# A change to a kernel

A Trainium2 kernel in raw Bass for eight cores. Each change is traced through the code before it is run; then its result is given, and at the end why.

## The inputs

From the reference program:

~~~python
kernel_name = 'mk_prb_d1_jaxref_2048_5a4065'
def setup_inputs(seed: int = 0):
    np.random.seed(seed)
    _w = jnp.asarray
    def _L0_attn_setup():
        import jax, jax.numpy as jnp
        import numpy as np
        NUM_HEADS = 16
        LN_EPS = 1e-05
        def _rope(x):
            S, D = (x.shape[-2], x.shape[-1])
            rot = D // 2
            inv_freq = 1.0 / 10000.0 ** (jnp.arange(0, rot, 2, dtype=jnp.float32) / rot)
            ang = jnp.arange(S, dtype=jnp.float32)[:, None] * inv_freq[None, :]
            ang = jnp.repeat(ang, 2, axis=-1)
            cos, sin = (jnp.cos(ang), jnp.sin(ang))
            xr, xp = (x[..., :rot], x[..., rot:])
            x1, x2 = (xr[..., 0::2], xr[..., 1::2])
            rot_half = jnp.stack((-x2, x1), axis=-1).reshape(xr.shape)
            xr = xr * cos + rot_half * sin
            return jnp.concatenate([xr, xp], axis=-1)
        key = jax.random.key(seed)
        k1, k2, k3 = jax.random.split(key, 3)
        B, S, D = (4, 2048, 2048)
        X = jax.random.normal(k1, (B, S, D), dtype=jnp.float32)
        ln_w = jnp.ones((D,), dtype=jnp.float32)
        ln_b = jnp.zeros((D,), dtype=jnp.float32)
        W_in = jax.random.normal(k2, (D, 3 * D), dtype=jnp.float32) * 0.02
        W_out = jax.random.normal(k3, (D, D), dtype=jnp.float32) * 0.02
        return {'X': X, 'ln_w': ln_w, 'ln_b': ln_b, 'W_in': W_in, 'W_out': W_out}
    _L0_attn_in = _L0_attn_setup()
    def _L0_ffn_setup():
        import jax, jax.numpy as jnp
        import numpy as np
        ZERO_POINT = 128.0
        def _dequant(wq, scale):
            return (wq.astype(jnp.float32) - ZERO_POINT) * scale[:, None]
        key = jax.random.key(seed)
        ks = jax.random.split(key, 7)
        H, I = (2048, 8192)
        B, S = (2, 2048)
        hidden_state = jax.random.normal(ks[0], (B, S, H), dtype=jnp.float32)
        gate_w = jax.random.randint(ks[1], (I, H), 0, 256, dtype=jnp.int32)
        up_w = jax.random.randint(ks[2], (I, H), 0, 256, dtype=jnp.int32)
        down_w = jax.random.randint(ks[3], (H, I), 0, 256, dtype=jnp.int32)
        gate_scale = jax.random.uniform(ks[4], (I,), dtype=jnp.float32) * 0.02
        up_scale = jax.random.uniform(ks[5], (I,), dtype=jnp.float32) * 0.02
        down_scale = jax.random.uniform(ks[6], (H,), dtype=jnp.float32) * 0.02
        return {'hidden_state': hidden_state, 'gate_w': gate_w, 'gate_scale': gate_scale, 'up_w': up_w, 'up_scale': up_scale, 'down_w': down_w, 'down_scale': down_scale}
    _L0_ffn_in = _L0_ffn_setup()
    _d = {
        "L0_attn_X": _L0_attn_in["X"],
        "L0_attn_ln_w": _L0_attn_in["ln_w"],
        "L0_attn_ln_b": _L0_attn_in["ln_b"],
        "L0_attn_W_in": _L0_attn_in["W_in"],
        "L0_attn_W_out": _L0_attn_in["W_out"],
        "L0_ffn_gate_w": _L0_ffn_in["gate_w"],
        "L0_ffn_gate_scale": _L0_ffn_in["gate_scale"],
        "L0_ffn_up_w": _L0_ffn_in["up_w"],
        "L0_ffn_up_scale": _L0_ffn_in["up_scale"],
        "L0_ffn_down_w": _L0_ffn_in["down_w"],
        "L0_ffn_down_scale": _L0_ffn_in["down_scale"],
    }
    _x0 = _d["L0_attn_X"]
    _d["L0_attn_X"] = jax.random.normal(jax.random.fold_in(jax.random.key(seed), 1), (4, 2048, 2048), dtype=_x0.dtype)
    del _x0
    return _d
~~~

## The kernel

This version passes the check below. Parts that the changes do not touch are left out, as marked.

~~~python
import math
from contextlib import ExitStack
import numpy as np
import ml_dtypes
import concourse.bass as bass
import concourse.mybir as mybir
from concourse.bass_utils import run_bass_kernel_spmd
F32 = mybir.dt.float32
BF16 = mybir.dt.bfloat16
AF = mybir.ActivationFunctionType
ALU = mybir.AluOpType
AX = mybir.AxisListType
BF = ml_dtypes.bfloat16
B, S, D, NH, DH, II = 4, 2048, 2048, 16, 128, 8192
ND = D // 128
NT = S // 128
NTO = 8
NI = II // 128
NJ = 64
SCALE = 1.0 / math.sqrt(DH)
EPS = 1e-5
# ... lines 22 to 49 left out
FILL = [[] for _ in range(64)]
_ORDER = ([(_k, _h) for _k in (0, 1) for _h in range(12)] + [(_k, _h) for _k in (0, 1) for _h in (12, 13)]
          + [(_k, _h) for _k in range(2, 8) for _h in range(14)])
for _i, _item in enumerate(_ORDER):
    FILL[2 + _i * 61 // len(_ORDER)].append(_item)
LATE = [8, 9, 10, 11, 0, 12, 1, 2, 13, 3, 4, 14, 5, 6, 15, 7] + list(range(16, 32))
WHOLE = [sum(_t >= 8 for _t in LATE[:_i + 1]) for _i in range(32)]
BEGUN = [_i + 1 - WHOLE[_i] for _i in range(32)]
PRODUCTS = [(1, 4), (3, 0), (0, 3), (4, 2), (2, 1), (5, 5), (6, 6)]
CASTS = [[[] for _ in range(64)] for _ in range(7)]
for _g in range(7):
    for _q in range(8):
        CASTS[_g][1 + 2 * _q].append(("w", 24 * (_g + 1) + 16 + _q))
        if _g < 6:
            CASTS[_g][17 + 2 * _q].append(("w", 24 * (_g + 2) + _q))
            CASTS[_g][41 + 2 * _q].append(("w", 24 * (_g + 2) + 8 + _q))
    for _q in range(10 if _g < 6 else 4):
        CASTS[_g][44 + 2 * _q].append(("o", 10 * _g + _q))
PARTS = [("w", _n) for _n in range(40)] + [_part for _steps in CASTS for _step in _steps for _part in _step]
RING = {_part: _i for _i, _part in enumerate(PARTS)}
# ... lines 70 to 72 left out
COMING = list(range(13)) + [15, 13, 14]
ORD = [COMING.index(_t) for _t in range(16)]
BY_SCALAR, BY_POOL = [(3, 4), (5, 5), (7, 7), (7, 8)], [(0, 1), (3, 3), (4, 5), (8, 8)]
LAST = [3, 3, 3, 2]
BY_VECTOR = [(1, 3, 5, 7), (0, 1, 3, 5, 7, 9, 11, 13), (1, 4, 7, 10, 13), (1, 4, 7, 10, 13)]
# ... lines 78 to 83 stand in the diff
        d = {}
        def din(name, shape, dtype):
            d[name] = nc.dram_tensor(name, shape, dtype, kind="ExternalInput").ap()
        din("xb", [S, D], F32)
        din("wip", [24, 128, 4096], F32)
# ... lines 89 to 95 stand in the diff
        din("lnbc", [128, ND], F32)
        din("gscp", [128, NI], F32)
        din("uscp", [128, NI], F32)
        din("dsp", [4, 128, 512], F32)
        din("idf", [128, 128], F32)
        d["out"] = nc.dram_tensor("out", [NTO * 128, D], F32, kind="ExternalOutput").ap()
        d["xns"] = nc.dram_tensor("xns", [1024, D], BF16, kind="Internal").ap()
        d["accs"] = nc.dram_tensor("accs", [NTO * 128, D], F32, kind="Internal").ap()
        d["wobs"] = nc.dram_tensor("wobs", [4, 128, 8192], BF16, kind="Internal").ap()
        d["hs"] = nc.dram_tensor("hs", [14, 128, 2048], BF16, kind="Internal").ap()
        d["ctxs"] = nc.dram_tensor("ctxs", [NH, 128, 1024], BF16, kind="Internal").ap()
        self.d = d
        def at(name, shape, dtype, offset):
            return nc.alloc_sbuf_tensor_at(name, shape, dtype, offset=offset)
# ... lines 110 to 114 left out
        self.nmr = at("nmr_sb", [128, NT], F32, c + 2880)
        self.r1p = at("r1p", [128, NT], F32, c + 2944)
# ... lines 117 to 157 left out
        self.xt = [at(f"xt{t}", [128, D], F32, o) for t, o in enumerate(xt_at)]
        self.y = [at(f"y{i}", [128, D], BF16, o) for i, o in enumerate((124672, 202496, 218880, 222976))]
        self.ctxf = at("ctxf", [128, NH * 1024], BF16, a)
        self.early = [at(f"early{i}", [128, 512], F32, a + 32768 + 2048 * i) for i in range(8)]
        wob_at = [145152, a + 49152, 87808, 145152]
        self.wob = [at(f"wob{i}", [128, 8192], BF16, o) for i, o in enumerate(wob_at)]
        self.xst = [at(f"xst{i}", [128, 512], F32, (161536, 136960)[i // 4] + 2048 * (i % 4)) for i in range(8)]
        self.hres = [at(f"hres{i}", [128, 2048], BF16, a + 4096 * i) for i in range(16)]
        self.wc = [at(f"wc{i}", [128, 7168], BF16, 87808 + 14336 * i) for i in range(2)]
        self.wr = [at(f"wr{i}", [128, 4096], BF16, 116480 + 8192 * i) for i in range(2)]
        self.sg = [at(f"sg{i}", [128, 2048], F32, 132864 + 8192 * i) for i in range(2)]
        self.su = at("su", [128, 2048], F32, 149248)
        self.sd = at("sd", [128, 512], F32, 157440)
        self.scg = at("scg", [128, 512], F32, 159488)
        self.sf = at("sf", [128, 512], F32, 227072)
        self.hring = [at(f"hring{i}", [128, 2048], BF16, 161536 + 4096 * i) for i in range(2)]
        self.bc = [at(f"bc{i}", [128, 8, 512], BF16, 169728 + 8192 * k) for i, k in enumerate((0, 6, 2, 3, 4, 5, 1))]
# ... lines 175 to 184 stand in the diff
        self.pst = b[2:6]
        self.psc = b[2:4]
        self.pcx = b[4:6]
        self.pm2 = b[6]
        self.pmi = b[7]
        self.po = b[0:4]
        sem = lambda name: st.enter_context(nc.semaphore(name))
# ... lines 192 to 198 left out
        self.s_vself = sem("s_vself")
# ... lines 200 to 241 left out
        self.s_r1p = sem("s_r1p")
# ... lines 243 to 247 left out
        self.s_pr = sem("s_pr")
        self.s_m = sem("s_m")
        self.s_sn = sem("s_sn")
        self.s_c = sem("s_c")
        self.s_f = sem("s_f")
# ... lines 253 to 268 stand in the diff
        return 28 * p + PLACE[p][tile] + 1
    def sync(self, e):
        d = self.d
        self.load_x(e, 0)
        for i, (name, dst) in enumerate([("lnwc", self.lnw), ("lnbc", self.lnb), ("idf", self.idf)]):
            e.dma_start(out=dst[:, :], in_=d[name][:, :]).then_inc(self.s_const[i], 16)
# ... lines 275 to 319 left out
        for i, (name, dst) in enumerate([("gscp", self.gsc), ("uscp", self.usc)]):
            e.dma_start(out=dst[:, :], in_=d[name][:, :]).then_inc(self.s_const[3 + i], 16)
# ... lines 322 to 359 left out
        self.load_job(e, 0)
        e.wait_ge(self.s_bc, 5)
        self.load_job(e, 1)
        e.wait_ge(self.s_po, 16)
        self.load_wob(e, 3)
        for j in range(2, NJ):
# ... lines 366 to 392 stand in the diff
        for q in range(8):
            self.load_wpart(e, 8 * j + q)
    def load_wpart(self, e, n):
        self.load_part(e, ("w", n))
    def load_part(self, e, part):
        i, (kind, n) = RING[part], part
        if i >= 4:
            before = PARTS[i - 4]
            if before[0] == "w":
                e.wait_ge(self.s_wc, before[1] + 1)
            else:
                self.store_part(e, before)
        src = (self.d["wip"][n // 8, :, n % 8 * 512:(n % 8 + 1) * 512] if kind == "w"
               else self.d["wop"][n // 16, :, n % 16 * 512:(n % 16 + 1) * 512])
        e.dma_start(out=self.wf32[i % 4][:, :], in_=src).then_inc(self.s_wl[i % 4], 16)
# ... lines 408 to 412 left out
    def load_turns(self, e, t):
        for name, dst in (("cosp", self.cos), ("sinp", self.sin)):
            e.dma_start(out=dst[:, t * 512:(t + 1) * 512], in_=self.d[name][:, t * 512:(t + 1) * 512]
# ... lines 416 to 432 left out
    def load_rows(self, e, dst, f, t):
        e.dma_start_transpose(out=dst[:, :, :],
                              in_=self.d["xns"][t * 512:(t + 1) * 512, f * 1024:(f + 1) * 1024]
                              ).then_inc(self.s_xl, 16)
    def load_wob(self, e, fg):
        for q in range(2):
            e.wait_ge(self.s_ws[q], 16 * 8 * (fg + 1))
        e.dma_start(out=self.wob[fg][:, :], in_=self.d["wobs"][fg, :, :]).then_inc(self.s_wob[fg], 16)
# ... lines 441 to 456 stand in the diff
        self.out_tensor(e)
        self.gate_tensor(e)
        self.down_tensor(e)
    def first_tensor(self, e):
        e.wait_ge(self.s_const[2], 16)
        e.wait_ge(self.s_bs, 2)
        for _ in range(40):
# ... lines 464 to 643 left out
    def out_tensor(self, e):
# ... lines 645 to 656 left out
        for i in range(4, 32):
# ... lines 658 to 663 left out
            first = 14 if LATE[i] < 8 else 0
            for h in range(first, NH):
                self.outproj(e, i, h, first)
    def outproj(self, e, i, h, first):
        fg, tb = LATE[i] // NTO, LATE[i] % NTO
        m = e.matmul(self.po[i % 4][:, :], self.ctxf[:, h * 1024 + tb * 128:h * 1024 + (tb + 1) * 128],
                     self.wob[fg][:, h * 512:(h + 1) * 512], start=(h == first), stop=(h == NH - 1))
        if h == NH - 1:
            m.then_inc(self.s_po, 1)
    def gate_tensor(self, e):
        e.wait_ge(self.s_bc, 5)
        for j in range(NJ):
            e.wait_ge(self.s_pr, j + 1)
            for i, (w, b) in enumerate(PRODUCTS):
                n = 7 * j + i
                if n >= 8:
                    self.taken_tensor(e, n - 8)
                elif n < 4:
                    e.wait_ge(self.s_poe, WHOLE[28 + n])
                for c in range(8):
                    m = e.matmul(self.bank[n % 8][:, :], self.wc[j % 2][:, w * 1024 + c * 128:w * 1024 + (c + 1) * 128],
                                 self.bc[b][:, c, :], start=(c == 0), stop=(c == 7))
                m.then_inc(self.s_m, 1)
    def taken_tensor(self, e, n):
        j, i = n // 7, n % 7
        if i in (0, 2, 5, 6):
            e.wait_ge(self.s_sn, 4 * j + {0: 1, 2: 2, 5: 3, 6: 4}[i])
# ... lines 691 to 722 stand in the diff
    def vector(self, e):
        for dst, val in ((self.halves, 0.0), (self.ones_f, 1.0), (self.eps_c, EPS),
                         (self.eps2_c, EPS * EPS)):
            e.memset(dst[:, :], val).then_inc(self.s_vconst, 1)
# ... lines 727 to 735 left out
    def first_vector(self, e):
# ... lines 737 to 746 left out
        e.tensor_scalar(self.xt[7][:, :], self.xt[7][:, :], self.ngm[:, 7:8], self.sc[:, 7:8], ALU.add, ALU.mult
# ... lines 748 to 782 left out
    def stats_vector(self, e, t):
# ... lines 784 to 793 left out
        e.tensor_scalar(self.ngm[:, t:t + 1], self.mv[:, t, 0:1], -1.0, None, ALU.mult).then_inc(self.s_ng, 1)
    def odd_vector(self, e, k, cs):
        for c in cs:
            n = 16 * k + c
            e.wait_ge(self.s_tr, n + 1)
            e.tensor_scalar(self.xn2[k][:, c * 512:(c + 1) * 512], self.pst[n % 4][:, :], self.lnw[:, c:c + 1],
                            self.lnb[:, c:c + 1], ALU.mult, ALU.add).then_inc(self.s_td, 1)
    def turn_vector(self, e, p, r):
# ... lines 802 to 812 left out
        dst, size = (self.q2[p % 2], 1024) if kind[0] == "Q" else (self.k2[p % 2], 2048)
# ... lines 814 to 826 left out
    def bound_vector(self, e, p):
# ... lines 828 to 830 left out
        e.wait_ge(self.s_vself, self.nv)
        self.vmark(e.tensor_add(self.qm[:, :], self.qm[:, :], self.km[:, :]))
        e.wait_ge(self.s_vself, self.nv)
# ... lines 834 to 862 left out
    def sum_vector(self, e, u, part):
# ... lines 864 to 874 left out
        if part == 2:
            e.wait_ge(self.s_sm, 3 * u + 3)
            self.vmark(e.tensor_add(t[:, 0:1024], t[:, 0:1024], t[:, 1024:2048]))
            e.wait_ge(self.s_vself, self.nv)
# ... lines 879 to 881 left out
    def scale_vector(self, e, u):
# ... lines 883 to 889 left out
        if g < 7:
            if g >= 2:
                e.wait_ge(self.s_cd[h % 2], 16 * (g - 1))
            dst, o = self.ctx[g % 2], h % 2 * 1024 + qg * 512
        else:
            dst, o = self.ctxf, h * 1024 + qg * 512
        e.tensor_mul(dst[:, o:o + 512], self.pcx[u % 2][:, :], self.rb[:, :]).then_inc(self.s_cx, 1)
    def out_vector(self, e):
# ... lines 898 to 907 left out
        e.tensor_scalar(self.r1p[:, 0:NTO], self.rstd[:, 0:NTO], 1.0, None, ALU.add)
        e.tensor_mul(self.nmr[:, 0:NTO], self.ngm[:, 0:NTO], self.rstd[:, 0:NTO]).then_inc(self.s_r1p, 1)
        e.wait_ge(self.s_po, 24)
        self.prep_first(e, 0)
        self.prep_second(e, 0)
    def rows_of_products(self, e, lo, hi):
        e.wait_ge(self.s_xl, 64)
        x1t, x2u, x1u, x2t = self.bc[0], self.bc[1], self.x1u, self.x2t
        for dst, one, two, op in ((2, x1t, x2u, ALU.add), (3, x1u, x2u, ALU.subtract), (4, x2t, x1t, ALU.subtract),
                                  (5, x1t, x1u, ALU.add), (6, x2t, x2u, ALU.add))[lo:hi]:
            e.tensor_tensor(self.bc[dst][:, :, :], one[:, :, :], two[:, :, :], op).then_inc(self.s_bc, 1)
# ... lines 919 to 934 stand in the diff
        e.tensor_add(wc[:, 2048:4096], wr[:, 0:2048], wc[:, 0:2048])
    def prep_second(self, e, j):
        wr, wc = self.wr[j % 2], self.wc[j % 2]
        e.tensor_add(wc[:, 4096:5120], wc[:, 0:1024], wc[:, 1024:2048])
        e.tensor_tensor(wc[:, 5120:6144], wr[:, 1024:2048], wc[:, 0:1024], ALU.subtract)
        e.tensor_tensor(wc[:, 6144:7168], wr[:, 0:1024], wc[:, 1024:2048], ALU.subtract).then_inc(self.s_pr, 1)
    def gate_vector(self, e):
        for j in range(NJ):
            p = j // 2
# ... lines 944 to 950 stand in the diff
                e.wait_ge(self.s_h, 2 * p if j % 2 else 2 * p - 2)
            e.tensor_add(c2t, b[:, :], self.sd[:, :]).then_inc(self.s_c, 1)
            if j + 1 < NJ:
                self.prep_second(e, j + 1)
            e.wait_ge(self.s_sn, 4 * j + 2)
            e.wait_ge(self.s_m, 7 * j + 4)
            e.tensor_add(c2u, a[:, :], self.scg[:, :]).then_inc(self.s_c, 1)
            e.tensor_add(c1t, a[:, :], self.sd[:, :]).then_inc(self.s_c, 1)
            e.wait_ge(self.s_c, 6 * j + 2)
            e.tensor_tensor(c2u, c2u, b[:, :], ALU.subtract).then_inc(self.s_c, 1)
            e.wait_ge(self.s_m, 7 * j + 5)
# ... lines 962 to 995 stand in the diff
    def scalar(self, e):
        self.first_scalar(e)
        self.attn_scalar(e)
# ... lines 999 to 1056 left out
    def scale_scalar(self, e, t):
        e.wait_ge(self.s_mv, ORD[t] + 1)
        self.amark(e.activation(self.lnv[:, t:t + 1], self.mv[:, t:t + 1, 1], AF.Ln, bias=self.eps2_c[:, :],
                                scale=1.0 + EPS))
        e.wait_ge(self.s_aself, self.na)
        e.activation(self.sc[:, t:t + 1], self.lnv[:, t:t + 1], AF.Exp, scale=-0.5).then_inc(self.s_sc, 1)
    def row_scalar(self, e, t, size):
# ... lines 1064 to 1067 left out
        e.activation(self.xt[t][:, 0:size], self.xt[t][:, 0:size], AF.Identity, bias=self.nm[:, t:t + 1],
                     scale=self.sc[:, t:t + 1]).then_inc(self.s_xha, 1)
    def dev_scalar(self, e, k):
# ... lines 1071 to 1074 left out
        e.activation(self.rstd[:, lo:hi], self.ln2[:, lo:hi], AF.Exp, scale=-0.5).then_inc(self.s_rs, 1)
    def chunks_scalar(self, e, k, cs):
        for c in cs:
            n = 16 * k + c
            e.wait_ge(self.s_tr, n + 1)
            e.activation(self.xn2[k][:, c * 512:(c + 1) * 512], self.pst[n % 4][:, :], AF.Identity,
                         bias=self.lnb[:, c:c + 1], scale=self.lnw[:, c:c + 1]).then_inc(self.s_te, 1)
    def made_scalar(self, e, kind, t):
        self.evict_scalar(e, 0, PLACE[0][kind, t])
    def evict_scalar(self, e, p, i):
        kind, t = TILES[p][i]
        n = 28 * p + i
        src = self.pj[n % 2]
        e.wait_ge(self.s_pj, n + 1)
        if kind == "V":
            if p >= 2:
                e.wait_ge(self.s_av, 64 * (p - 1))
            e.activation(self.v2[p % 2][:, t * 256:(t + 1) * 256], src[:, 0:256], AF.Copy).then_inc(self.s_ev, 1)
        elif kind[1] == "R":
# ... lines 1094 to 1099 left out
            e.activation(self.rraw[r % 2][:, :], src[:, :], AF.Copy).then_inc(self.s_ev, 1)
        else:
            dst, size = (self.q2[p % 2], 1024) if kind[0] == "Q" else (self.k2[p % 2], 2048)
# ... lines 1103 to 1105 left out
            e.activation(dst[0:64, size + t * 512:size + t * 512 + 512], src[64:128, :], AF.Copy).then_inc(self.s_ev, 1)
    def attn_scalar(self, e):
        for n in range(64 * 8):
# ... lines 1109 to 1117 left out
            e.activation(self.ebig[:, kb * 512:kb * 512 + 512], self.psc[n % 2][:, :], AF.Exp,
                         bias=self.biasc[g % 2][:, hh:hh + 1], scale=SCALE).then_inc(self.s_ex, 1)
# ... lines 1120 to 1123 left out
            else:
                for k, h in FILL[s]:
                    if h == 13:
                        e.wait_ge(self.s_pf, k + 1)
                        e.activation(self.early[k][:, :], self.po[k % 2][:, :], AF.Copy).then_inc(self.s_pp, 1)
    def out_scalar(self, e):
        for i in range(32):
            t, fg = LATE[i] % NTO, LATE[i] // NTO
            dst = self.d["accs"][t * 128:(t + 1) * 128, fg * 512:(fg + 1) * 512]
            if fg == 0:
                e.wait_ge(self.s_poa, BEGUN[i])
                e.dma_start(out=dst, in_=self.early[t][:, :]).then_inc(self.s_ae, 16)
            else:
# ... lines 1137 to 1140 left out
                e.activation(self.xst[n % 8][:, :], self.po[i % 4][:, :], AF.Copy).then_inc(self.s_poe, 1)
                e.wait_ge(self.s_poe, n + 1)
                e.dma_start(out=dst, in_=self.xst[n % 8][:, :]).then_inc(self.s_as[n % 8], 16)
    def gate_scalar(self, e):
# ... lines 1145 to 1149 left out
        for j in range(NJ):
# ... lines 1151 to 1153 left out
            e.wait_ge(self.s_m, 7 * j + 1)
            if j:
                e.wait_ge(self.s_c, 6 * (j - 1) + 3)
            e.activation(self.sd[:, :], d[:, :], AF.Copy).then_inc(self.s_sn, 1)
            if j:
                self.finish_scalar(e, j - 1, 0)
            e.wait_ge(self.s_m, 7 * j + 3)
            if j:
                e.wait_ge(self.s_ad, 2 * j)
            e.activation(self.scg[:, :], c[:, :], AF.Copy).then_inc(self.s_sn, 1)
            self.finish_scalar(e, j, 2)
            self.finish_scalar(e, j, 1)
            e.wait_ge(self.s_m, 7 * j + 6)
            if j:
                e.wait_ge(self.s_ad, 2 * j - 1)
            e.activation(self.sf[:, :], f[:, :], AF.Copy).then_inc(self.s_sn, 1)
            e.wait_ge(self.s_m, 7 * j + 7)
            e.activation(self.scg[:, :], g[:, :], AF.Copy).then_inc(self.s_sn, 1)
        self.finish_scalar(e, NJ - 1, 3)
        self.finish_scalar(e, NJ - 1, 0)
    def finish_scalar(self, e, j, t):
        p, up = j // 2, j % 2
        dst = (self.su if up else self.sg[p % 2])[:, t * 512:(t + 1) * 512]
        if t in (1, 2):
            e.wait_ge(self.s_c, 6 * j + (5 if t == 1 else 1))
        else:
            e.wait_ge(self.s_ad, 2 * j + (2 if t == 0 else 1))
        scale = (self.usc if up else self.gsc)[:, 2 * p + t // 2:2 * p + t // 2 + 1]
# ... lines 1182 to 1213 stand in the diff
            self.cast_part(e, ("w", q))
        self.row_pool(e, 4, 0)
        self.y_pool(e, 0)
        self.y_pool(e, 1)
# ... lines 1218 to 1255 left out
        for j in range(NJ):
            p = j // 2
            dst = self.su if j % 2 else self.sg[p % 2]
            c1t, c2u = dst[:, 0:512], dst[:, 1536:2048]
# ... lines 1260 to 1265 left out
            if j % 2 == 0:
                continue
            h = self.hres[p] if p < 16 else self.hring[p % 2]
            if p >= 18:
                e.wait_ge(self.s_hd[p % 2], 16 * ((p - 16) // 2))
            for half in (1, 0):
                e.wait_ge(self.s_f, 4 * j + (3 if half else 4))
# ... lines 1273 to 1278 stand in the diff
    def cast_part(self, e, part):
        i, (kind, n) = RING[part], part
        e.wait_ge(self.s_wl[i % 4], 16 * (i // 4 + 1))
        if kind == "o":
# ... lines 1283 to 1290 left out
    def row_pool(self, e, t, first):
        e.wait_ge(self.s_sc, ORD[t] + 1)
        e.wait_ge(self.s_ng, ORD[t] + 1)
        e.tensor_scalar(self.xt[t][:, first:], self.xt[t][:, first:], self.ngm[:, t:t + 1], self.sc[:, t:t + 1],
                        ALU.add, ALU.mult).then_inc(self.s_xhp, 1)
    def y_pool(self, e, n):
# ... lines 1297 to 1307 left out
        e.tensor_scalar(self.y[YBUF[n]][:, :], self.xt[t][:, :], self.rstd[:, t:t + 1], self.sqa[:, t:t + 1],
                        ALU.mult, ALU.mult).then_inc(self.s_y, 1)
# ... lines 1310 to 1330 left out
def host_prep(inputs):
    X = np.asarray(inputs["L0_attn_X"], dtype=np.float32)
    ln_w = np.asarray(inputs["L0_attn_ln_w"], dtype=np.float32)
    ln_b = np.asarray(inputs["L0_attn_ln_b"], dtype=np.float32)
    W_in = np.ascontiguousarray(np.asarray(inputs["L0_attn_W_in"], dtype=np.float32))
    W_out = np.asarray(inputs["L0_attn_W_out"], dtype=np.float32)
    gw = np.asarray(inputs["L0_ffn_gate_w"])
    uw = np.asarray(inputs["L0_ffn_up_w"])
    dw = np.asarray(inputs["L0_ffn_down_w"])
    gs = np.asarray(inputs["L0_ffn_gate_scale"], dtype=np.float32)
    us = np.asarray(inputs["L0_ffn_up_scale"], dtype=np.float32)
    ds = np.asarray(inputs["L0_ffn_down_scale"], dtype=np.float32)
    wip = np.empty((24, 128, 4096), np.float32)
    turned = np.concatenate([np.arange(0, 64), np.arange(128, 192), np.arange(64, 128), np.arange(192, 256)])
    for g in range(8):
        for w, base in enumerate((0, 2048, 4096)):
            blk = W_in[:, base + 2 * g * 128: base + 2 * g * 128 + 256]
            if w < 2:
                blk = blk[:, turned]
            wip[g * 3 + w] = blk.reshape(16, 128, 256).transpose(1, 0, 2).reshape(128, 4096)
    wop = np.empty((4, 128, 8192), np.float32)
    for fg in range(4):
        blk = W_out[:, fg * 512:(fg + 1) * 512]
        wop[fg] = blk.reshape(16, 128, 512).transpose(1, 0, 2).reshape(128, 8192)
    def pack_gu(wq):
        a = wq.astype(np.float32).astype(BF)
        a = a.reshape(32, 2, 128, 2, 8, 128).transpose(0, 5, 1, 3, 4, 2)
        a = np.stack([a[:, :, 0, 1], a[:, :, 1, 0], a[:, :, 0, 0], a[:, :, 1, 1]], axis=2)
        return np.ascontiguousarray(a).reshape(32, 128, 4096)
# ... lines 1360 to 1367 stand in the diff
        lnbc=np.ascontiguousarray(ln_b.reshape(ND, 128).T),
        gscp=np.ascontiguousarray(gs.reshape(NI, 128).T),
        uscp=np.ascontiguousarray(us.reshape(NI, 128).T),
        dsp=np.ascontiguousarray(np.broadcast_to(ds.reshape(4, 1, 512), (4, 128, 512))),
        idf=np.eye(128, dtype=np.float32),
    )
    inv_freq = (1.0 / (10000.0 ** (np.arange(0, 64, 2, dtype=np.float32)
                                   / np.float32(64.0)))).astype(np.float32)
    in_maps = []
    for c in range(8):
        b, qh = c // 2, c % 2
        off = qh * 1024
        pos = (np.arange(S) + off) % S
        ang = pos[:, None].astype(np.float32) * inv_freq[None, :]
        ang2 = np.repeat(ang, 2, axis=1)
        m = dict(shared)
        cos, sin = np.cos(ang2).T.astype(np.float32), np.sin(ang2).T.astype(np.float32)
        m["cosp"] = np.ascontiguousarray(np.concatenate([cos, cos], axis=0))
        sin[0::2] *= -1.0
        m["sinp"] = np.ascontiguousarray(np.concatenate([sin, sin], axis=0))
        m["xb"] = np.ascontiguousarray(np.concatenate([X[b, off:], X[b, :off]], axis=0))
        in_maps.append(m)
    return in_maps
def kernel(**inputs):
    in_maps = host_prep(inputs)
    nc = build_program()
    res = run_bass_kernel_spmd(nc, in_maps, core_ids=list(range(8)))
    Y = np.empty((B, S, D), np.float32)
# ... lines 1396 to 1400 left out
~~~

## The check

Each version is built for the chip and then run in the instruction-level simulator with its race detector on. The run must end, and the outputs must be finite and agree with the reference within bounds. A version can fail by a data race, a semaphore race, a deadlock, NaN or inf, wrong values, a read of memory that it has not written, or a refusal by the build. The simulator fills memory that was never written with NaN and refuses most reads of bytes that still belong to an earlier tile.

## Change 1, to the kernel above

~~~diff
--- before.py
+++ after.py
@@ -78,6 +78,33 @@
 BY_REST = [tuple(_c for _c in range(16) if _c not in _cs) for _cs in BY_VECTOR]
 OUT = [(_n % 16 in BY_VECTOR[_n // 16], sum((_i % 16 in BY_VECTOR[_i // 16]) == (_n % 16 in BY_VECTOR[_n // 16])
                                             for _i in range(_n + 1))) for _n in range(64)]
+GROUPS = [[(0, (2, 3), (1024, 1536, "-")), (4, (3,), (0, 1024, "+"))],
+          [(0, (1, 3), (0,)), (4, (0, 1), (0, 512, "-"))],
+          [(4, (2, 0), (1536,)), (0, (0, 3), (0, 1536, "+"))],
+          [(4, (0,), (512, 1536, "+"))]]
+BLOCKS = [(2, 3), (0, 1, 3), (0, 2, 3), (0,)]
+STEPS = 128
+PAIRS = list(range(16)) + [30, 31] + list(range(16, 30))
+RAW = [(_i, _b) for _i in range(STEPS) for _b in BLOCKS[_i // 16 % 4]]
+RAWS = {_x: _n for _n, _x in enumerate(RAW)}
+MADE = []
+for _i in range(STEPS):
+    _g, _row = _i // 16 % 4, []
+    for _j, _x in enumerate(GROUPS[_g]):
+        if len(_x[2]) == 3:
+            _by_vector = _i < 2 or (_g == 0 and _j == 1) or (_g == 3 and _i % 2 == 0)
+            _row.append((_j, "v" if _by_vector else "p"))
+    MADE.append(_row)
+COUNT = {_e: [sum(_x[1] == _e for _row in MADE[:_i + 1] for _x in _row) for _i in range(STEPS)] for _e in "vp"}
+DONE = []
+DONE_STEP = []
+for _f in range(2):
+    DONE += [(_t, 2 * _f + 1, 4 + _t) for _t in range(4)] + [(_t, 2 * _f, _t) for _t in range(4)]
+    for _t in range(4):
+        DONE += [(4 + _t, 2 * _f, 4 + _t), (4 + _t, 2 * _f + 1, 8 + _t)]
+    DONE_STEP += [64 * _f + _k for _k in (36, 39, 42, 45)]
+    DONE_STEP += ([64 + _k for _k in (3, 4, 5, 6, 7, 7, 8, 8, 9, 9, 10, 10)] if _f == 0 else
+                  [64 + _k for _k in (53, 55, 57, 59)] + [128] * 8)
 class Program:
     def __init__(self, nc, st):
         self.nc = nc
@@ -89,7 +116,7 @@
         din("wop", [4, 128, 8192], F32)
         din("gbp", [32, 128, 4096], BF16)
         din("ubp", [32, 128, 4096], BF16)
-        din("dwp", [32, 128, 4096], BF16)
+        din("dwp", [128, 128, 1024], BF16)
         din("cosp", [128, S], F32)
         din("sinp", [128, S], F32)
         din("lnwc", [128, ND], F32)
@@ -175,10 +202,16 @@
         self.x1u = at("x1u", [128, 8, 512], BF16, 104192)
         self.x2t = at("x2t", [128, 8, 512], BF16, 128768)
         self.hback = [at(f"hback{i}", [128, 2048], BF16, 169728 + 4096 * i) for i in range(14)]
-        self.accl = [at(f"accl{i}", [128, 512], F32, 132864 + 2048 * i) for i in range(8)]
-        self.xl = [at(f"xl{i}", [128, 512], F32, o) for i, o in enumerate((157440, 159488, 227072))]
-        self.dtmp = [at(f"dtmp{i}", [128, 512], F32, 149248 + 2048 * i) for i in range(2)]
-        self.dsc = [at(f"dsc{i}", [128, 512], F32, 153344 + 2048 * i) for i in range(2)]
+        self.hall = [at("hall0", [128, 16, 2048], BF16, a), at("hall1", [128, 2, 2048], BF16, 161536),
+                     at("hall2", [128, 14, 2048], BF16, 169728)]
+        self.raw = [at(f"raw{i}", [128, 1024], BF16, 116480 + 2048 * i) for i in range(8)]
+        self.wd = [[at(f"wd{i}{j}", [128, 1024], BF16, 87808 + 4096 * i + 2048 * j) for j in range(2)] for i in range(2)]
+        self.hd = [[at(f"hd{i}{j}", [128, 2, 512], BF16, o) for j, o in enumerate(os)]
+                   for i, os in enumerate(((96000, 98048), (100096, 157440)))]
+        self.xl = [at(f"xl{i}", [128, 512], F32, 102144 + 2048 * i) for i in range(3)]
+        self.accl = [at(f"accl{i}", [128, 512], F32, 108288 + 2048 * i) for i in range(3)]
+        self.dsc = [at(f"dsc{i}", [128, 512], F32, o) for i, o in enumerate((114432, 159488))]
+        self.sums = [at(f"sums{i}", [128, 512], F32, 132864 + 2048 * i) for i in range(12)]
         self.bank = [nc.alloc_psum_tensor(f"bank{i}", [128, 512], F32) for i in range(8)]
         b = self.bank
         self.pj = b[0:2]
@@ -253,16 +286,23 @@
         self.s_ad = sem("s_ad")
         self.s_h = sem("s_h")
         self.s_hd = [sem(f"s_hd{i}") for i in range(2)]
-        self.s_hb = sem("s_hb")
+        self.s_hb = [sem(f"s_hb{i}") for i in range(7)]
         self.s_ds = [sem(f"s_ds{i}") for i in range(2)]
-        self.s_dk = sem("s_dk")
-        self.s_dt = sem("s_dt")
-        self.s_dv = sem("s_dv")
-        self.s_do = sem("s_do")
+        self.s_lr = [sem(f"s_lr{i}") for i in range(8)]
+        self.s_wd = sem("s_wd")
+        self.s_hv = sem("s_hv")
+        self.s_hp = sem("s_hp")
+        self.s_sp = sem("s_sp")
+        self.s_pg = sem("s_pg")
+        self.s_ed = sem("s_ed")
+        self.s_ea = sem("s_ea")
         self.s_lx = [sem(f"s_lx{i}") for i in range(3)]
+        self.s_la = [sem(f"s_la{i}") for i in range(3)]
         self.s_rx = sem("s_rx")
-        self.s_la = [sem(f"s_la{i}") for i in range(8)]
-        self.s_st = [sem(f"s_st{i}") for i in range(8)]
+        self.s_ra = sem("s_ra")
+        self.s_fm = sem("s_fm")
+        self.s_fn = sem("s_fn")
+        self.s_st = [sem(f"s_st{i}") for i in range(12)]
         self.nv = 0
         self.na = 0
     def evicted(self, p, tile):
@@ -366,27 +406,28 @@
             self.load_job(e, j)
             if j >= 37 and j % 2:
                 self.spill_h(e, (j - 5) // 2)
-        for k in range(3):
-            self.load_job(e, NJ + k)
+        for n in range(8):
+            e.wait_ge(self.s_pr, NJ - 1 if n < 4 else NJ)
+            self.load_raw(e, n)
+        for p in range(28, 30):
+            e.wait_ge(self.s_hd[p % 2], 16 * 7)
+        e.wait_ge(self.s_m, 7 * NJ)
+        for i in range(2):
+            self.load_h(e, i)
         e.wait_ge(self.s_h, 64)
         for q in range(2):
             self.load_ds(e, q)
-        for p in range(28, 30):
-            e.wait_ge(self.s_hd[p % 2], 16 * 7)
-        e.wait_ge(self.s_m, 7 * NJ)
-        for i in range(7):
-            self.load_h(e, i)
-        self.load_job(e, NJ + 3)
-        for i in range(7, 14):
-            self.load_h(e, i)
-        for k in range(4, 32):
-            self.load_job(e, NJ + k)
-            if k in (10, 18):
-                q = k // 8 + 1
-                e.wait_ge(self.s_dv, 8 * (q - 1))
-                self.load_ds(e, q)
-        for r in range(8):
-            e.wait_ge(self.s_st[r], 16 * 4)
+        for n in range(8, len(RAW)):
+            if n % 2 == 0 and n // 2 - 3 < 7:
+                for i in (2 * (n // 2 - 3), 2 * (n // 2 - 3) + 1):
+                    self.load_h(e, i)
+            if RAW[n] == (75, 2):
+                e.wait_ge(self.s_fn, 16)
+                for q in (2, 3):
+                    self.load_ds(e, q)
+            self.load_raw(e, n)
+        for i in range(12):
+            e.wait_ge(self.s_st[i], 16 * (4 if 4 <= i < 8 else 2))
     def load_x(self, e, t):
         e.dma_start(out=self.xt[t][:, :], in_=self.d["xb"][t * 128:(t + 1) * 128, :]).then_inc(self.s_ldx[t], 16)
     def load_w(self, e, j):
@@ -441,16 +482,22 @@
     def load_job(self, e, j):
         if j >= 2:
             e.wait_ge(self.s_pr, j - 1)
-        src = self.d["dwp"][j - NJ, :, :] if j >= NJ else self.d["ubp" if j % 2 else "gbp"][j // 2, :, :]
+        src = self.d["ubp" if j % 2 else "gbp"][j // 2, :, :]
         e.dma_start(out=self.wr[j % 2][:, :], in_=src).then_inc(self.s_lw[j % 2], 16)
     def spill_h(self, e, p):
         if p < 30:
             e.wait_ge(self.s_h, 2 * p + 2)
             e.dma_start(out=self.d["hs"][p - 16, :, :], in_=self.hring[p % 2][:, :]).then_inc(self.s_hd[p % 2], 16)
     def load_h(self, e, i):
-        e.dma_start(out=self.hback[i][:, :], in_=self.d["hs"][i, :, :]).then_inc(self.s_hb, 16)
+        e.dma_start(out=self.hback[i][:, :], in_=self.d["hs"][i, :, :]).then_inc(self.s_hb[i // 2], 16)
     def load_ds(self, e, q):
         e.dma_start(out=self.dsc[q % 2][:, :], in_=self.d["dsp"][q, :, :]).then_inc(self.s_ds[q % 2], 16)
+    def load_raw(self, e, n):
+        i, b = RAW[n]
+        if n >= 8:
+            e.wait_ge(self.s_wd, RAW[n - 8][0] + 1)
+        e.dma_start(out=self.raw[n % 8][:, :], in_=self.d["dwp"][64 * (i // 64) + 16 * b + i % 16, :, :]
+                    ).then_inc(self.s_lr[n % 8], 16)
     def tensor(self, e):
         self.first_tensor(e)
         self.attn_tensor(e)
@@ -691,32 +738,72 @@
         else:
             e.wait_ge(self.s_c, 6 * j + {1: 4, 3: 3, 4: 6}[i])
     def down_tensor(self, e):
-        for k in range(32):
-            q, kk = k // 8, k % 8
-            e.wait_ge(self.s_pr, NJ + k + 1)
-            if k == 0:
-                e.wait_ge(self.s_h, 32)
-            if k == 4:
-                e.wait_ge(self.s_hb, 16 * 14)
-            if k == 7:
+        for i in range(STEPS):
+            f, g, k = i // 64, i // 16 % 4, i % 16
+            e.wait_ge(self.s_wd, i + 1)
+            e.wait_ge(self.s_hv, COUNT["v"][i])
+            if COUNT["p"][i]:
+                e.wait_ge(self.s_hp, COUNT["p"][i])
+            if i == 16:
                 e.wait_ge(self.s_h, 64)
-            for tb in range(8):
-                if kk == 0 and q:
-                    e.wait_ge(self.s_dv, 8 * (q - 1) + tb + 1)
-                elif kk == 0:
-                    self.taken_tensor(e, 7 * NJ - 8 + tb)
-                for i in range(8):
-                    m = e.matmul(self.bank[tb][:, :], self.inner(8 * kk + i, tb),
-                                 self.wc[k % 2][:, i * 512:(i + 1) * 512], start=(kk == 0 and i == 0),
-                                 stop=(kk == 7 and i == 7))
-                if kk == 7:
-                    m.then_inc(self.s_dt, 1)
-                elif tb == 7:
-                    m.then_inc(self.s_dk, 1)
-    def inner(self, block, tb):
-        p, o = block // 2, block % 2 * 1024 + tb * 128
-        rows = self.hres[p] if p < 16 else self.hback[p - 16] if p < 30 else self.hring[p % 2]
-        return rows[:, o:o + 128]
+                for q in range(7):
+                    e.wait_ge(self.s_hb[q], 32)
+            for j, (first, _, rows) in enumerate(GROUPS[g]):
+                for t in range(4):
+                    if k == 0:
+                        self.free_tensor(e, f, g, j, t)
+                    for o in range(2):
+                        src = (self.hd[i % 2][j][:, o, t * 128:(t + 1) * 128] if len(rows) == 3
+                               else self.rows_of(k, rows[0] + t * 128, 128)[:, o, :])
+                        m = e.matmul(self.bank[first + t][:, :], src, self.wd[i % 2][j][:, o * 512:(o + 1) * 512],
+                                     start=(k == 0 and o == 0), stop=(k == 15 and o == 1))
+                    if k == 15:
+                        m.then_inc(self.s_pg, 1)
+            if k < 15:
+                m.then_inc(self.s_sp, 1)
+    def rows_of(self, k, o, size):
+        if k < 8:
+            return self.hall[0][:, 2 * k:2 * k + 2, o:o + size]
+        if k == 8:
+            return self.hall[1][:, :, o:o + size]
+        return self.hall[2][:, 2 * (k - 9):2 * (k - 9) + 2, o:o + size]
+    def free_tensor(self, e, f, g, j, t):
+        if g == 0 and f == 0:
+            self.taken_tensor(e, 7 * NJ - 8 + (t if j == 0 else 4 + t))
+        elif g == 0:
+            e.wait_ge(self.s_ed, 18 + 2 * t if j == 0 else 26 + 2 * t)
+        elif g == 1:
+            e.wait_ge(self.s_ed, 32 * f + t + 1)
+            if j:
+                e.wait_ge(self.s_ea, 8 * f + t + 1)
+        elif g == 2:
+            e.wait_ge(self.s_ed, 32 * f + (5 if j == 0 else 9) + t)
+        else:
+            e.wait_ge(self.s_ed, 32 * f + 13 + t)
+            e.wait_ge(self.s_ea, 8 * f + 5 + t)
+    def left(self, e, i):
+        if i % 16 == 15:
+            e.wait_ge(self.s_pg, self.products(i // 16 + 1))
+        else:
+            e.wait_ge(self.s_sp, i + 1 - i // 16)
+    def products(self, n):
+        return 28 * (n // 4) + 8 * (n % 4)
+    def sum_rows(self, e, i, engine):
+        k = i % 16
+        for j, by in MADE[i]:
+            if by != engine:
+                continue
+            if i < 2:
+                e.wait_ge(self.s_m, 7 * (NJ - 1))
+            else:
+                self.left(e, i - 2)
+            if i < 16 and k == 8:
+                e.wait_ge(self.s_h, 64)
+            if i < 16 and k > 8:
+                e.wait_ge(self.s_hb[k - 9], 32)
+            one, two, op = GROUPS[i // 16 % 4][j][2]
+            e.tensor_tensor(self.hd[i % 2][j][:, :, :], self.rows_of(k, one, 512), self.rows_of(k, two, 512),
+                            ALU.add if op == "+" else ALU.subtract).then_inc(self.s_hv if engine == "v" else self.s_hp, 1)
     def vmark(self, inst):
         inst.then_inc(self.s_vself, 1)
         self.nv += 1
@@ -919,16 +1006,8 @@
     def prep_first(self, e, j):
         wr, wc = self.wr[j % 2], self.wc[j % 2]
         e.wait_ge(self.s_lw[j % 2], 16 * (j // 2 + 1))
-        if 2 <= j <= NJ + 1:
+        if j >= 2:
             e.wait_ge(self.s_m, 7 * (j - 1))
-        elif j > NJ and (j - NJ) % 8 == 1:
-            e.wait_ge(self.s_dt, j - NJ - 1)
-        elif j > NJ:
-            k = j - NJ - 2
-            e.wait_ge(self.s_dk, k - k // 8 + 1)
-        if j >= NJ:
-            e.tensor_scalar(wc[:, 0:4096], wr[:, :], -128.0, None, ALU.add).then_inc(self.s_pr, 1)
-            return
         self.vmark(e.tensor_scalar(wc[:, 0:2048], wr[:, 2048:4096], -128.0, None, ALU.add))
         self.vmark(e.tensor_scalar(wr[:, 0:2048], wr[:, 0:2048], -128.0, None, ALU.add))
         e.wait_ge(self.s_vself, self.nv)
@@ -944,7 +1023,10 @@
             b, a, x = (self.bank[(7 * j + i) % 8] for i in (1, 3, 4))
             dst = self.su if j % 2 else self.sg[p % 2]
             c1t, c1u, c2t, c2u = (dst[:, 512 * i:512 * i + 512] for i in range(4))
-            self.prep_first(e, j + 1)
+            if j + 1 < NJ:
+                self.prep_first(e, j + 1)
+            else:
+                self.weights_vector(e, 0)
             e.wait_ge(self.s_sn, 4 * j + 1)
             e.wait_ge(self.s_m, 7 * j + 2)
             if p >= 2 - j % 2:
@@ -962,34 +1044,111 @@
             e.tensor_add(c1u, x[:, :], self.scg[:, :]).then_inc(self.s_c, 1)
             e.wait_ge(self.s_c, 6 * j + 3)
             e.tensor_tensor(c1t, c1t, x[:, :], ALU.subtract).then_inc(self.s_c, 1)
+    def weights_vector(self, e, i):
+        if i < 2:
+            e.wait_ge(self.s_m, 7 * (NJ - 1))
+        else:
+            self.left(e, i - 2)
+        group = GROUPS[i // 16 % 4]
+        for j, (_, parts, _) in enumerate(group):
+            for b in parts:
+                n = RAWS[i, b]
+                e.wait_ge(self.s_lr[n % 8], 16 * (n // 8 + 1))
+            raw, dst = [self.raw[RAWS[i, b] % 8] for b in parts], self.wd[i % 2][j]
+            if len(parts) == 1:
+                m = e.tensor_scalar(dst[:, :], raw[0][:, :], -128.0, None, ALU.add)
+            else:
+                m = e.tensor_tensor(dst[:, :], raw[0][:, :], raw[1][:, :], ALU.subtract)
+        m.then_inc(self.s_wd, 1)
+        self.sum_rows(e, i, "v")
     def down_vector(self, e):
-        e.wait_ge(self.s_r1p, 1)
-        for k in range(32):
-            if k < 31:
-                self.prep_first(e, NJ + k + 1)
-            if 1 <= k % 8 <= 4:
-                for tb in (2 * (k % 8) - 2, 2 * (k % 8) - 1):
-                    self.rest_vector(e, 8 * (k // 8) + tb)
-            if k % 8 < 7:
-                continue
-            q = k // 8
-            e.wait_ge(self.s_ds[q % 2], 16 * (q // 2 + 1))
-            for tb in range(8):
-                n = 8 * q + tb
-                e.wait_ge(self.s_dt, n + 1)
-                if n >= 2:
-                    e.wait_ge(self.s_do, n - 1)
-                e.tensor_mul(self.dtmp[n % 2][:, :], self.bank[tb][:, :], self.dsc[q % 2][:, :]).then_inc(self.s_dv, 1)
-                e.wait_ge(self.s_dv, n + 1)
-                e.wait_ge(self.s_rx, n + 1)
-                e.tensor_add(self.accl[tb][:, :], self.accl[tb][:, :], self.dtmp[n % 2][:, :]).then_inc(self.s_do, 1)
-    def rest_vector(self, e, n):
-        tb, x = n % 8, self.xl[n % 3]
-        e.wait_ge(self.s_lx[n % 3], 16 * (n // 3 + 1))
-        self.vmark(e.tensor_scalar(x[:, :], x[:, :], self.r1p[:, tb:tb + 1], self.nmr[:, tb:tb + 1], ALU.mult, ALU.add))
-        e.wait_ge(self.s_la[tb], 16 * (n // 8 + 1))
-        e.wait_ge(self.s_vself, self.nv)
-        e.tensor_add(self.accl[tb][:, :], self.accl[tb][:, :], x[:, :]).then_inc(self.s_rx, 1)
+        e.wait_ge(self.s_h, 64)
+        n = 0
+        for i in range(1, STEPS + 1):
+            g = i // 16 - 1
+            if i % 16 == 1 and i > 16:
+                self.add_first(e, g)
+            if i < STEPS:
+                self.weights_vector(e, i)
+            if i % 16 == 1 and i > 16:
+                self.add_rest(e, g)
+            while n < 32 and DONE_STEP[n] == i < STEPS:
+                self.finish_vector(e, n)
+                n += 1
+        self.add_first(e, 7)
+        while n < 32:
+            if n == 28:
+                self.add_rest(e, 7)
+            self.finish_vector(e, n)
+            n += 1
+    def adds(self, e, dst, one, two, op=ALU.add):
+        e.tensor_tensor(dst[:, :], one[:, :], two[:, :], op).then_inc(self.s_ed, 1)
+    def add_first(self, e, n):
+        f, g = n // 4, n % 4
+        at, b, base = self.sums, self.bank, self.products(n)
+        if g == 0:
+            for t in range(4):
+                if f:
+                    e.wait_ge(self.s_st[t], 16)
+                e.wait_ge(self.s_pg, base + 4 + t + 1)
+                e.tensor_copy(at[t][:, :], b[4 + t][:, :]).then_inc(self.s_fm, 1)
+                e.wait_ge(self.s_fm, self.copied(f, t))
+                self.adds(e, at[t], at[t], b[t])
+        elif g == 1:
+            for t in range(4):
+                if f:
+                    e.wait_ge(self.s_st[8 + t], 16)
+                e.wait_ge(self.s_pg, base + 4 + t + 1)
+                e.tensor_copy(at[8 + t][:, :], b[4 + t][:, :]).then_inc(self.s_fm, 1)
+                e.wait_ge(self.s_fm, self.copied(f, 4 + t))
+                self.adds(e, at[8 + t], at[8 + t], b[t])
+        elif g == 2:
+            for t in range(4):
+                e.wait_ge(self.s_ed, 32 * f + t + 1)
+                e.wait_ge(self.s_pg, base + t + 1)
+                self.adds(e, at[t], at[t], b[4 + t])
+        else:
+            for t in range(2):
+                self.add_last(e, f, t, base)
+    def copied(self, f, t):
+        return t + 1 if f == 0 else 8 + 16 + t + 1
+    def add_rest(self, e, n):
+        f, g = n // 4, n % 4
+        at, b, base = self.sums, self.bank, self.products(n)
+        if g == 1:
+            for t in range(4):
+                e.wait_ge(self.s_ea, 8 * f + t + 1)
+                e.wait_ge(self.s_pg, base + t + 1)
+                self.adds(e, at[4 + t], at[4 + t], b[t])
+        elif g == 2:
+            for t in range(4):
+                e.wait_ge(self.s_pg, base + 4 + t + 1)
+                e.wait_ge(self.s_ed, 32 * f + 13 + t)
+                self.adds(e, at[t], at[t], b[t])
+                e.wait_ge(self.s_ed, 32 * f + 5 + t)
+                self.adds(e, at[8 + t], at[8 + t], b[t], ALU.subtract)
+        elif g == 3:
+            for t in range(2, 4):
+                self.add_last(e, f, t, base)
+    def add_last(self, e, f, t, base):
+        at, b = self.sums, self.bank
+        e.wait_ge(self.s_pg, base + t + 1)
+        e.wait_ge(self.s_ea, 8 * f + 5 + t)
+        self.adds(e, at[4 + t], at[4 + t], b[4 + t])
+        e.wait_ge(self.s_ed, 32 * f + 18 + 2 * t)
+        self.adds(e, at[8 + t], at[8 + t], b[4 + t])
+    def finish_vector(self, e, n):
+        _, q, slot = DONE[n]
+        f, o, t = n // 16, n % 16, slot % 4
+        dst = self.sums[slot]
+        e.wait_ge(self.s_ds[q % 2], 16 * (f + 1))
+        e.wait_ge(self.s_ed, 32 * f + (9 + t if o < 4 else 17 + 2 * t if o < 8 else 25 + 2 * t if slot < 8 else 26 + 2 * t))
+        e.tensor_mul(dst[:, :], dst[:, :], self.dsc[q % 2][:, :]).then_inc(self.s_fm, 1)
+        e.wait_ge(self.s_ra, n + 1)
+        e.wait_ge(self.s_fm, self.scaled(n))
+        e.tensor_add(dst[:, :], dst[:, :], self.xl[n % 3][:, :]).then_inc(self.s_fn, 1)
+    def scaled(self, n):
+        return n + 1 + (8 if n < 16 else 16)
     def amark(self, inst):
         inst.then_inc(self.s_aself, 1)
         self.na += 1
@@ -1182,32 +1341,46 @@
         e.activation(dst, dst, AF.Identity if up else AF.Silu, scale=scale).then_inc(self.s_f, 1)
     def down_scalar(self, e):
         e.wait_ge(self.s_h, 64)
-        for tb in range(8):
-            self.load_acc(e, tb)
-        for q in range(4):
-            for n in range(8 * q, 8 * q + 8):
-                self.load_rest(e, n)
-            for n in range(8 * q, 8 * q + 8):
-                self.store_out(e, n)
-            if q < 3:
-                for n in range(8 * q, 8 * q + 8):
-                    e.wait_ge(self.s_st[n % 8], 16 * (q + 1))
-                    self.load_acc(e, n + 8)
+        e.wait_ge(self.s_m, 7 * NJ)
+        e.wait_ge(self.s_r1p, 1)
+        for n in range(3):
+            self.load_rest(e, n)
+        for n in range(2):
+            self.rest_scalar(e, n)
+        for n in range(32):
+            f, o = n // 16, n % 16
+            if o == 0:
+                self.copy_scalar(e, f, 0)
+            if o == 4:
+                self.copy_scalar(e, f, 2)
+            self.store_out(e, n)
+            if n + 3 < 32:
+                self.load_rest(e, n + 3)
+            if n + 2 < 32:
+                self.rest_scalar(e, n + 2)
+    def copy_scalar(self, e, f, g):
+        for t in range(4):
+            if g:
+                e.wait_ge(self.s_st[4 + t], 16 * (2 * f + 1))
+            elif f:
+                e.wait_ge(self.s_st[4 + t], 16 * 2)
+            e.wait_ge(self.s_pg, self.products(4 * f + g) + (0 if g else 4) + t + 1)
+            e.activation(self.sums[4 + t][:, :], self.bank[4 + t][:, :], AF.Copy).then_inc(self.s_ea, 1)
+    def rest_scalar(self, e, n):
+        tb = DONE[n][0]
+        e.wait_ge(self.s_lx[n % 3], 16 * (n // 3 + 1))
+        e.activation(self.xl[n % 3][:, :], self.xl[n % 3][:, :], AF.Identity, bias=self.nmr[:, tb:tb + 1],
+                     scale=self.r1p[:, tb:tb + 1]).then_inc(self.s_rx, 1)
     def load_rest(self, e, n):
-        t, fg = n % 8, n // 8
-        if n >= 3:
-            e.wait_ge(self.s_rx, n - 2)
-        e.dma_start(out=self.xl[n % 3][:, :], in_=self.d["xb"][t * 128:(t + 1) * 128, fg * 512:(fg + 1) * 512]
-                    ).then_inc(self.s_lx[n % 3], 16)
-    def load_acc(self, e, n):
-        t, fg = n % 8, n // 8
-        e.dma_start(out=self.accl[t][:, :], in_=self.d["accs"][t * 128:(t + 1) * 128, fg * 512:(fg + 1) * 512]
-                    ).then_inc(self.s_la[t], 16)
+        tb, q, _ = DONE[n]
+        for name, dst, sem in (("xb", self.xl, self.s_lx), ("accs", self.accl, self.s_la)):
+            e.dma_start(out=dst[n % 3][:, :], in_=self.d[name][tb * 128:(tb + 1) * 128, q * 512:(q + 1) * 512]
+                        ).then_inc(sem[n % 3], 16)
     def store_out(self, e, n):
-        t, fg = n % 8, n // 8
-        e.wait_ge(self.s_do, n + 1)
-        e.dma_start(out=self.d["out"][t * 128:(t + 1) * 128, fg * 512:(fg + 1) * 512], in_=self.accl[t][:, :]
-                    ).then_inc(self.s_st[t], 16)
+        tb, q, slot = DONE[n]
+        e.wait_ge(self.s_fn, n + 1)
+        e.dma_start(out=self.d["out"][tb * 128:(tb + 1) * 128, q * 512:(q + 1) * 512], in_=self.sums[slot][:, :]
+                    ).then_inc(self.s_st[slot], 16)
     def gpsimd(self, e):
         self.row_pool(e, 3, 1024)
         for q in range(4):
@@ -1273,6 +1446,15 @@
                 o = half * 1024
                 e.tensor_mul(h[:, o:o + 1024], self.sg[p % 2][:, o:o + 1024], self.su[:, o:o + 1024]
                              ).then_inc(self.s_h, 1)
+        n = 0
+        for i in range(STEPS + 1):
+            if i < STEPS:
+                self.sum_rows(e, i, "p")
+            while n < 32 and DONE_STEP[n] <= min(i + 3, STEPS):
+                e.wait_ge(self.s_rx, n + 1)
+                e.wait_ge(self.s_la[n % 3], 16 * (n // 3 + 1))
+                e.tensor_add(self.xl[n % 3][:, :], self.xl[n % 3][:, :], self.accl[n % 3][:, :]).then_inc(self.s_ra, 1)
+                n += 1
     def cast_pool(self, e, j):
         for q in range(8):
             self.cast_part(e, ("w", 8 * j + q))
@@ -1360,8 +1542,8 @@
     gbp = pack_gu(gw)
     ubp = pack_gu(uw)
     a = dw.astype(np.float32).astype(BF)
-    a = a.reshape(4, 512, 8, 8, 128)
-    dwp = np.ascontiguousarray(a.transpose(0, 2, 4, 3, 1)).reshape(32, 128, 4096)
+    a = a.reshape(2, 2, 512, 32, 2, 128)[:, :, :, PAIRS].reshape(2, 2, 512, 16, 2, 2, 128)
+    dwp = np.ascontiguousarray(a.transpose(0, 5, 1, 3, 6, 4, 2)).reshape(128, 128, 1024)
     shared = dict(
         wip=wip, wop=wop, gbp=gbp, ubp=ubp, dwp=dwp,
         lnwc=np.ascontiguousarray(ln_w.reshape(ND, 128).T),
~~~

### Trace

1. The diff in order.
 - Tables: `GROUPS`, `BLOCKS`, `RAW`, `MADE`, `COUNT`, `DONE`, `DONE_STEP` describe a seven-product down projection in 128 steps.
 - `dwp` becomes [128,128,1024].
 - SBUF: `hall`, `raw` (116480 to 132864), `wd`, `hd`, `xl`, `accl`, `dsc`, `sums` (132864 to 157440).
 - Semaphores: `s_hb` is split in seven; new are `s_lr`, `s_wd`, `s_hv`, `s_hp`, `s_sp`, `s_pg`, `s_ed`, `s_ea`, `s_ra`, `s_fm`, `s_fn`.
 - Sync loads raw weights, h rows and scales. Tensor runs the products. Vector makes weights, some row sums, the combinations and the finish.
 - Scalar copies banks 4 to 7, scales `xl` and stores. Pool makes the other row sums and adds `accl` to `xl`.
 - Host: `PAIRS` reorders `dw`.

2. Is the algebra right? Row offsets 0, 512, 1024, 1536 are A11, A21, A12, A22. The host transpose (0,5,1,3,6,4,2) makes b = 2·khalf + qi, so b 0..3 are B11, B12, B21, B22. The products are P1=(A12−A22)(B21−B22), P2=(A11+A12)B22, P3=A11(B12−B22), P4=(A11−A21)(B11−B12), P5=A22(B21−B11), P6=(A11+A22)(B11−B22), P7=(A21+A22)B11. The sums are C11=P1+P2+P5+P6, C12=P2+P3, C21=P5+P7, C22=P4+P3−P6+P7. Each expands correctly. The differences cancel the 128, and the single-part weights subtract it. `PAIRS` (0..15, 30, 31, 16..29) matches `hall[0]`, `hall[1]`, `hall[2]`. Values hold.

3. Do the new buffers overlay live data? `wd` and `hd` other than `hd[1][1]` lie in 87808 to 102144, the old `wc[0]`, last read by job 62. `e.wait_ge(self.s_m, 7 * (NJ - 1))` covers it. `xl`, `accl` and `dsc[0]` lie in `wc[1]`, behind `s_m` 448. `hd[1][1]` (old `sd`) and `sums` follow `s_h` 64. Raw 0..3 wait `s_pr` 63 and raw 4..7 wait 64, the last readers of `wr[0]` and `wr[1]`. Closed.

4. Are the h rows present? Step 0 reads p=0,1, and the vector's earlier `s_h` wait of 60 covers them. For i<16, k=8 waits `s_h` 64 and k>8 waits `s_hb[k-9]` 32, the full count of two DMAs. Tensor waits for all of them at i=16. Nothing is unwritten.

5. Counts of the step semaphores. `left(14)` asks `s_sp` 15, `left(15)` asks `s_pg` 8, `left(63)` asks 28. Tensor posts one `s_sp` per step except k=15, so 15 after step 14 is right. `s_lr[n%8]` at 16·(n//8+1) counts one DMA per slot, and a refill waits `s_wd` of the step that read the slot. Consistent.

6. Do banks change hands safely from Tensor's side? Per half, `s_ed` runs 1..4 (P1), 5..8 and 9..12 (P3), 13..16 (P5), 17..24 (P6 twice), 25..32 (P7 twice). `free_tensor` asks t+1, 5+t, 9+t, 13+t, and 18+2t or 26+2t for the next half, with `s_ea` where Scalar reads too. `copied(1,0)`=25 follows 8 copies and 16 scalings, and `scaled(16)`=33 follows 32. These agree.

7. Scalar and Vector both read bank 4+t after the same `s_pg` value, in groups 0 and 2: `e.activation(self.sums[4 + t]..., self.bank[4 + t]...)` beside `tensor_copy(at[t], b[4 + t])` or the P5 add. No wait orders the two reads. The Trainium skill's PSUM page counts two engines reading one bank and quadrant together as a collision. Whether this checker reports read against read is not settled by the printed lines, so this remains a possible bank conflict.

8. Can the `xl` ring stall Pool? Pool's add n waits `s_rx` n+1. `rest_scalar(n)` is issued after `store_out(n-2)`, which waits `s_fn` n−1. So add n needs `finish_vector(n-2)`. Pool performs add n inside loop trip i as soon as `DONE_STEP[n] <= min(i + 3, STEPS)`, before `sum_rows(i+1)`.

9. First half. Add 8 is due at 71, so Pool meets it at i=68 and needs finish 6, step 69. Vector step 69 needs tensor step 67, whose sums Pool has made. Add 10 (72) at i=69 needs finish 8 at 71, hence tensor step 69, also made. Add 14 (74) at i=71 needs finish 12 at 73 and tensor step 71. Each passes, with no step to spare in the last two.

10. Second half, the end. `DONE_STEP[16..19]` = 100, 103, 106, 109; 20..23 = 117, 119, 121, 123; 24..31 = 128. At i=125, `min(128, 128)` = 128, so the `while` admits all of n=24..31. Add 24 needs finish 22 (step 121). Add 25 needs finish 23 (step 123). Both can happen. Add 26 waits `s_rx` 27, so `rest_scalar(26)`, so `store_out(24)`, so `s_fn` 25, so `finish_vector(24)`.

11. When does finish 24 run? The vector loop's condition is `DONE_STEP[n] == i < STEPS`, false for 128, so it runs after the loop and after `self.add_first(e, 7)`. That call waits `s_pg` at products(7)+1 = 53, posted by Tensor at step 127 (k=15). Tensor's step 127 first waits `s_hp` for `COUNT["p"][127]`.

12. Does that count include a Pool sum not yet made? For i=127, `_i // 16 % 4` is 3 and i is odd, so `_by_vector` is false and the sum belongs to "p". Pool would make it in trip 127, but it stands in trip 125 at the wait for `s_rx` 27. The cycle is Pool add 26, Scalar rest 26, Scalar store 24, Vector finish 24, Tensor step 127, Pool sum 127. Could Scalar scale row 26 earlier? Only rows 0 and 1 are scaled ahead of the loop, and row 26 comes at n=24 after `store_out(24)`. No timing opens the cycle.

13. Weighing. Arithmetic, overlays and counts hold. The shared read of banks 4 to 7 would be met earlier but depends on how the checker treats two reads. The cycle at trip 125 is fixed by program order on four engines and is met on every schedule. The forecast is a run that stops near the end of the down projection, with Pool, Scalar, Vector and Tensor waiting on each other.

Verdict before the run: it deadlocks (chance of passing: 4 in 100).

### Result

The version read memory that it had not written, or went out of bounds.

~~~text
RuntimeError: Attempt to read data for sbuf tensor hall0_197 (id: 160) accessed memory that's potentially conflicting with
  - hres0_146 (line 136, 
~~~

## Trying a fix

The message refuses a read through `hall0_197` (id 160) because its bytes may conflict with `hres0_146` (line 136); its list is cut there. Pool's `e.tensor_mul(h[:, o:o + 1024], ...)` writes h through `self.hres[p]`. The change allocates `hall0` again at `a`, and `rows_of` reads it from step 0, but nothing ever wrote through `hall0`. Waits order those accesses; ownership still belongs to `hres0`. The slip repeats: `hring` writes pairs 30 and 31 for `hall1`, and `load_h` writes `hback` for `hall2`. Writer and reader must share one tensor, so all three lists become views of `hall`, covering multiply, spill and reload together. Steps 10 to 12's cycle and step 7's shared bank reads stand behind this fault, so they are mended too.

~~~diff
--- before.py
+++ after.py
@@ -190,5 +190,7 @@
         self.wob = [at(f"wob{i}", [128, 8192], BF16, o) for i, o in enumerate(wob_at)]
         self.xst = [at(f"xst{i}", [128, 512], F32, (161536, 136960)[i // 4] + 2048 * (i % 4)) for i in range(8)]
-        self.hres = [at(f"hres{i}", [128, 2048], BF16, a + 4096 * i) for i in range(16)]
+        self.hall = [at("hall0", [128, 16, 2048], BF16, a), at("hall1", [128, 2, 2048], BF16, 161536),
+                     at("hall2", [128, 14, 2048], BF16, 169728)]
+        self.hres = [self.hall[0][:, i, :] for i in range(16)]
         self.wc = [at(f"wc{i}", [128, 7168], BF16, 87808 + 14336 * i) for i in range(2)]
         self.wr = [at(f"wr{i}", [128, 4096], BF16, 116480 + 8192 * i) for i in range(2)]
@@ -198,11 +200,9 @@
         self.scg = at("scg", [128, 512], F32, 159488)
         self.sf = at("sf", [128, 512], F32, 227072)
-        self.hring = [at(f"hring{i}", [128, 2048], BF16, 161536 + 4096 * i) for i in range(2)]
+        self.hring = [self.hall[1][:, i, :] for i in range(2)]
         self.bc = [at(f"bc{i}", [128, 8, 512], BF16, 169728 + 8192 * k) for i, k in enumerate((0, 6, 2, 3, 4, 5, 1))]
         self.x1u = at("x1u", [128, 8, 512], BF16, 104192)
         self.x2t = at("x2t", [128, 8, 512], BF16, 128768)
-        self.hback = [at(f"hback{i}", [128, 2048], BF16, 169728 + 4096 * i) for i in range(14)]
-        self.hall = [at("hall0", [128, 16, 2048], BF16, a), at("hall1", [128, 2, 2048], BF16, 161536),
-                     at("hall2", [128, 14, 2048], BF16, 169728)]
+        self.hback = [self.hall[2][:, i, :] for i in range(14)]
         self.raw = [at(f"raw{i}", [128, 1024], BF16, 116480 + 2048 * i) for i in range(8)]
         self.wd = [[at(f"wd{i}{j}", [128, 1024], BF16, 87808 + 4096 * i + 2048 * j) for j in range(2)] for i in range(2)]
@@ -1366,4 +1366,8 @@
                 e.wait_ge(self.s_st[4 + t], 16 * 2)
             e.wait_ge(self.s_pg, self.products(4 * f + g) + (0 if g else 4) + t + 1)
+            if g:
+                e.wait_ge(self.s_ed, 32 * f + 13 + t)
+            else:
+                e.wait_ge(self.s_fm, self.copied(f, t))
             e.activation(self.sums[4 + t][:, :], self.bank[4 + t][:, :], AF.Copy).then_inc(self.s_ea, 1)
     def rest_scalar(self, e, n):
@@ -1451,5 +1455,5 @@
             if i < STEPS:
                 self.sum_rows(e, i, "p")
-            while n < 32 and DONE_STEP[n] <= min(i + 3, STEPS):
+            while n < 32 and DONE_STEP[n] <= (min(i + 3, STEPS - 1) if i < STEPS else STEPS):
                 e.wait_ge(self.s_rx, n + 1)
                 e.wait_ge(self.s_la[n % 3], 16 * (n // 3 + 1))
~~~

Every h byte is then written and read through the same `hall` tensor, at unchanged addresses and counts. Pool makes sum 127 before adds 24 to 31, which opens the cycle. Scalar's copies follow Vector's reads: `s_fm` 1 to 4 and 25 to 28, `s_ed` 13 to 16 and 45 to 48, none of which needs a later Scalar step. The risks are a left-out use of `hres` or `hring` that needs a tensor rather than a view, and a further fault hidden in the 128 steps. Chance of passing: 73 in 100.

The patched version passed the check.

The pass confirms that reads through `hall` are accepted once `hres`, `hring` and `hback` are views of it; those views quiet the check at unchanged addresses. The new `while` bound removes the cycle by the code, but neither it nor the two Scalar waits was tested alone, and the patched version was not run on a chip. The patch gives up the overlap of Scalar's copies with Vector's reads, and defers adds 24 and 25 to the last trip.

## Why change 1 failed

The check's text gives the deciding rule: most reads, under one tensor, of bytes that still belong to another are refused. Before the change `inner` read each row through the list that had filled it: `hres`, `hring` or `hback`. For this fault only the checker objects: the addresses are identical, and Vector's earlier `s_h` wait of 60 orders the first rows.

The trace in hindsight. Step 4 is where it failed. It checked `s_h` and `s_hb` and concluded "Nothing is unwritten"; step 3 checked what the new buffers overlay but left out `hall`. Both assumed that equal bytes suffice, and step 13 carried that into its finding that the overlays hold.

Steps 10 to 12 recount correctly: `products(7)` is 52, step 127 needs Pool's sum, and Pool stands at add 26 in trip 125. That cycle is real by the code but lay behind the refusal, so step 13 forecast the wrong failure. No run met the cycle: the patched version removed it together with the refusal.

Step 7 holds as a hazard of the chip. The Trainium skill's PSUM page records a ScalarE read with a VectorE read on one bank and quadrant as a collision. The runs do not settle whether this checker reports it: the first was refused for another reason, and the patched version orders the two reads.

To carry over. When a change adds a tensor over bytes that existing tensors fill, check that each read uses the tensor through which those bytes were last written, or a view of it; correct addresses and semaphores alone do not satisfy this checker.
